# A change to a kernel

A Trainium2 kernel in raw Bass. Each change is traced through the code before it is run; then its result is given, and at the end why.

## The inputs

From the reference program:

~~~python
kernel_name = 'mk_adaln_d2_jaxref_r8_1b7aad'
~~~

The reference program's inputs, by name, type and shape:

~~~text
L0_attn_x: float32 [2, 1024, 128]
L0_attn_Wq: float32 [128, 128]
L0_attn_Wk: float32 [128, 128]
L0_attn_Wv: float32 [128, 128]
L0_ffn_cn_w1: float32 [128, 128]
L0_ffn_cn_b1: float32 [128]
L0_ffn_cn_w2: float32 [128, 64]
L0_ffn_cn_b2: float32 [64]
L0_ffn_cn_w3: float32 [64, 32]
L0_ffn_cn_b3: float32 [32]
L0_ffn_cn_w4: float32 [32, 1]
L0_ffn_cn_b4: float32 [1]
L0_ffn_gc_w1: float32 [128, 64]
L0_ffn_gc_b1: float32 [64]
L0_ffn_gc_w2: float32 [64, 32]
L0_ffn_gc_b2: float32 [32]
L0_ffn_gc_w3: float32 [32, 1]
L0_ffn_gc_b3: float32 [1]
L0_ffn_adaptive_range: float32 [1]
L0_c: float32 [2, 128]
L0_wmod: float32 [128, 768]
L1_attn_norm_w: float32 [2, 128]
L1_attn_in_proj_w: float32 [2, 512, 128]
L1_attn_conv_w: float32 [2, 256, 4]
L1_attn_conv_b: float32 [2, 256]
L1_attn_x_proj_w: float32 [2, 40, 256]
L1_attn_dt_w: float32 [2, 256, 8]
L1_attn_dt_b: float32 [2, 256]
L1_attn_A_log: float32 [2, 256, 16]
L1_attn_Dp: float32 [2, 256]
L1_attn_out_w: float32 [2, 128, 256]
L1_ffn_ln_gamma: float32 [128]
L1_ffn_ln_beta: float32 [128]
L1_ffn_router_w: float32 [128, 8]
L1_ffn_gate_up_w: float32 [8, 128, 1024]
L1_ffn_down_w: float32 [8, 512, 128]
L1_ffn_shared_gate_up_w: float32 [128, 256]
L1_ffn_shared_down_w: float32 [128, 128]
L1_c: float32 [2, 128]
L1_wmod: float32 [128, 768]
~~~

## The kernel

This version passes the check below. Parts that the changes do not touch are left out, as marked.

~~~python
from contextlib import ExitStack
from itertools import count
import numpy as np
import concourse.bass as bass
from concourse import mybir
F32 = mybir.dt.float32
BF16 = mybir.dt.bfloat16
U32 = mybir.dt.uint32
ALU = mybir.AluOpType
ACT = mybir.ActivationFunctionType
AX_X = mybir.AxisListType.X
P = 128
NB = 2
S = 1024
D = 128
TOK = NB * S
NT = TOK // P
TB = S // P
CH = 512
NC = TOK // CH
H, HD = 16, 8
BH = NB * H
DI, DS, DTR, KW = 256, 16, 8, 4
NBLK = DI // P
NL = 2
E, FF = 8, 512
FB = FF // P
EPS = 1e-5
BETA = 0.6
CPL_COLS = ("cn_b1", "cn_b2", "cn_b3", "cn_w4", "cn_b4", "gc_b1", "gc_b2", "gc_w3", "gc_b3", "adaptive_range")
_keys = count()
class Track:
    def __init__(self, ctx, nc, engine, name):
        self.engine = engine
        self.sem = ctx.enter_context(nc.semaphore(f"done_{name}"))
        self.n = 0
        self.key = next(_keys)
        self.seen = {}
    def __call__(self, instruction):
        instruction.then_inc(self.sem, 1)
        self.n += 1
        return (self.sem, self.n, self.key)
    def need(self, *marks):
        for mark in marks:
            if mark is None:
                continue
            sem, n, key = mark
            if self.seen.get(key, 0) < n:
                self.engine.wait_ge(sem, n)
                self.seen[key] = n
    def last(self):
        return (self.sem, self.n, self.key) if self.n else None
class Arrival:
    def __init__(self, ctx, nc, name):
        self.sem = ctx.enter_context(nc.semaphore(name))
        self.n = 0
        self.key = next(_keys)
    def __call__(self, instruction):
        instruction.then_inc(self.sem, 16)
        self.n += 16
    def mark(self):
        return (self.sem, self.n, self.key)
class Event:
    def __init__(self, ctx, nc, name, engine, before=0, credit=32):
        self.sem = ctx.enter_context(nc.semaphore(name))
        self.credit = credit
        engine.sem_inc(self.sem, credit - before)
    def __call__(self, instruction, by=1):
        instruction.then_inc(self.sem, by)
        return instruction
    def wait(self, engine, count):
        engine.wait_ge(self.sem, count + self.credit)
class Banks:
    def __init__(self, tensors):
        self.tensors = tensors
        self.free = [()] * len(tensors)
        self.at = 0
    def take(self, writer):
        k = self.at % len(self.tensors)
        self.at += 1
        writer.need(*self.free[k])
        return k, self.tensors[k]
    def release(self, k, *marks):
        self.free[k] = marks
def build(nc, A, out):
    ctx = ExitStack()
    with ctx:
        V = Track(ctx, nc, nc.vector, "vector")
        S_ = Track(ctx, nc, nc.scalar, "scalar")
        G = Track(ctx, nc, nc.gpsimd, "gpsimd")
        T = Track(ctx, nc, nc.tensor, "tensor")
        Q = Track(ctx, nc, nc.sync, "sync")
        K = Kernel(nc, ctx, A, out, V, S_, G, T, Q)
# ... lines 94 to 99 left out
class Kernel:
    def __init__(self, nc, ctx, A, out, V, S_, G, T, Q):
        self.nc, self.ctx, self.A, self.out = nc, ctx, A, out
        self.V, self.S, self.G, self.T, self.Q = V, S_, G, T, Q
        self.tracks = (V, S_, G, T)
        self.serial = 0
    def sb(self, scope, name, shape, dt=F32):
        return scope.enter_context(self.nc.sbuf_tensor(name, shape, dt))
    def banks(self, scope, name, n, dt=F32):
        return Banks([scope.enter_context(self.nc.psum_tensor(f"{name}{k}", [P, CH], dt)) for k in range(n)])
    def settle(self):
        for t in self.tracks + (self.Q,):
            t.need(*[o.last() for o in self.tracks])
    def constants(self):
        nc, A, ctx = self.nc, self.A, self.ctx
# ... lines 115 to 193 left out
    def rstd(self, ts, src, scale, *marks):
        nc, G = self.nc, self.G
        G.need(self.m_half, *marks)
        a = G(nc.gpsimd.tensor_scalar(self.ve[:, ts], src, scale, EPS, ALU.mult, ALU.add))
        G.need(a)
        return G(nc.gpsimd.tensor_tensor(self.rs[:, ts], self.ve[:, ts], self.half[:, ts], ALU.pow))
# ... lines 200 to 218 left out
    def parts(self):
        cuts = (0, TB, 3 * TB // 2, NT)
        return [(t, e, slice(at, to), at // TB) for t, e, at, to in
                zip((self.V, self.V, self.G), (self.nc.vector, self.nc.vector, self.nc.gpsimd), cuts, cuts[1:])]
    def add_gated(self, src, l, i, marks):
        done = []
        for eng, e, ts, b in self.parts():
            n = ts.stop - ts.start
            eng.need(*marks[ts])
            row = self.mrow[l][:, b, i:i + 1, :].to_broadcast([P, n, D])
            m = eng(e.tensor_tensor(src[:, ts, :], src[:, ts, :], row, ALU.mult))
            eng.need(m)
            done += [eng(e.tensor_tensor(self.X[:, ts, :], self.X[:, ts, :], src[:, ts, :], ALU.add))] * n
        return done
# ... lines 233 to 256 left out
    def attention(self):
        nc, A, V, S_, G, T, Q = self.nc, self.A, self.V, self.S, self.G, self.T, self.Q
        with ExitStack() as scope:
            sb = lambda n, s, d=F32: self.sb(scope, n, s, d)
            parts = nc.dram_tensor("qk_parts", (2, 3, BH, HD, S), BF16, kind="Internal").ap()
# ... lines 262 to 269 left out
            NS = 4
# ... lines 271 to 281 left out
            KR, KM = 96, 99
# ... lines 283 to 297 left out
            ring_mm = ev("ring_mm", nc.tensor, 33)
# ... lines 299 to 305 left out
            ND = 12
            ORDER = ("EBEBBQBEBEBOBQTBEBEBDBQBEBEBBQB", "EBEBBQBEBEBBQTBEBEBBQBEBEBOBQDB")
            SC = float(HD) ** -0.5
            def load(h, s):
                s2_mm.wait(nc.sync, 8 * (h - 3))
                for i in range(3):
                    loaded[s](nc.sync.dma_start(kp[s][24 * i:24 * i + 24, :],
                                                parts[1][:, bass.ds(h, 1)].rearrange("p a d t -> (p a) d t")), 16)
                    for j in range(3):
                        loaded[s](nc.sync.dma_start(qp[s][24 * i + 8 * j:24 * i + 8 * j + 8, :],
                                                    parts[0][i, bass.ds(h, 1)].rearrange("a d t -> (a d) t")), 16)
            normed = self.layer_norm(self.X, (self.in_x.mark(),) * NT)
            with ExitStack() as pre:
                ring = self.banks(pre, "pre_ps", 8)
                self.mod_cols(0, ring)
                rows = [self.mod_rows_of(0, ring)]
                ht = self.turn(ring, normed, lambda b: self.mcol[0][:, 1, b:b + 1],
                               lambda b: self.mcol[0][:, 0, b:b + 1], (self.m_col,))
                p = [self.sb(pre, f"part{i}", [P, 2, TOK], BF16) for i in range(3)]
                rest = self.sb(pre, "part_rest", [P, 2, TOK])
# ... lines 326 to 328 left out
                for c in range(NC):
                    cs = slice(c * CH, (c + 1) * CH)
                    T.need(ht[c])
                    for side in range(2):
                        k, ps = ring.take(T)
                        mm = T(nc.tensor.matmul(ps[:], w[:, side, :], self.HT[:, cs], start=True, stop=True))
                        S_.need(mm)
                        a = S_(nc.scalar.activation(p[0][:, side, cs], ps[:], ACT.Copy))
# ... lines 337 to 345 left out
                    if c % 2:
                        b = c // 2
                        for side in range(2):
                            Q.need(*wrote[side, c], *wrote[side, c - 1])
                            for i in range(3):
                                to_dram[b](nc.sync.dma_start(
                                    parts[side, i, b * H:(b + 1) * H].rearrange("h d t -> (h d) t"),
                                    p[i][:, side, b * S:(b + 1) * S]))
                    k, ps = ring.take(T)
                    for j in range(4):
                        tile = 4 * c + j
                        mm = nc.tensor.matmul(ps[:, j * P:(j + 1) * P], self.HT[:, tile * P:(tile + 1) * P],
                                              w[:, 2, :], start=True, stop=True)
                    mm = T(mm)
                    S_.need(mm)
# ... lines 361 to 374 left out
            sc1 = scope.enter_context(nc.psum_tensor("score_q", [P, 2, CH], F32))
            sc2 = scope.enter_context(nc.psum_tensor("score_k", [P, 2, 2, CH], F32))
            avp = scope.enter_context(nc.psum_tensor("av_ps", [P, 2, CH], F32))
            class Ring:
                PAIR = 2 * (2 * TB + 1)
                base, p = -33, 0
                def step(self):
                    g, bank = self.base + self.p, (self.p + self.odd) % 2
                    self.p += 1
                    ring_read.wait(nc.tensor, g - 1)
                    return g, bank
                def enter(self, base, odd):
                    self.base, self.p, self.odd = base, 0, odd
                def here(self):
                    return self.base + self.p
            ring = Ring()
            def max_score(h, s, turn, j):
                if j == 0:
                    loaded[s].wait(nc.tensor, 16 * ND * (turn + 1))
                    split.wait(nc.vector, 5 * (h - 1))
                qt, kh = j // 2, j % 2
                g, bank = ring.step()
                ring_mm(nc.tensor.matmul(sc1[:, bank, :], qp[s][0:KR, qt * P:(qt + 1) * P],
                                         kp[s][0:KR, kh * CH:(kh + 1) * CH], start=True, stop=True))
                ring_mm.wait(nc.vector, g + 1)
                ring_read(nc.vector.tensor_reduce(mx[s % 2][:, qt, kh:kh + 1], sc1[:, bank, :], AX_X, ALU.max))
            def max_part(h, s, k, start):
                z, o, e = mx[s % 2], ms[s % 2], nc.gpsimd
                if k:
                    split.wait(e, 5 * h + k)
                    if k == 1:
                        ring_mm.wait(e, start)
                else:
                    ring_read.wait(nc.vector, start)
                split((lambda: nc.vector.tensor_reduce(nm[:], z[:], AX_X, ALU.max, negate=True),
                       lambda: e.tensor_copy(o[:, 0, :], nm[:]),
                       lambda: e.tensor_tensor(nr[:], nm[:], o[:, 0, :], ALU.subtract),
                       lambda: e.tensor_copy(o[:, 1, :], nr[:]),
                       lambda: e.tensor_tensor(o[:, 2, :], nr[:], o[:, 1, :], ALU.subtract))[k]())
            def max_turn(h, s, turn):
                split.wait(nc.tensor, 5 * h + 5)
                g, bank = ring.step()
                mtp = sc1[:, bank, 0:64].bitcast(BF16)
                ring_mm(nc.tensor.transpose(mtp[0:3 * TB, :], ms[s % 2][:].rearrange("p a k -> p (a k)"),
                                            self.identb[:]))
                ring_mm.wait(nc.vector, g + 1)
                max_in[(s - 2) % NS].wait(nc.vector, 48 * ((turn if s >= 2 else turn - 1) + 1))
                ring_read(nc.vector.tensor_copy(mt[s % 2][:], mtp[0:3 * TB, :]))
                ring_read.wait(nc.sync, g + 1)
                for i in range(3):
                    max_in[s](nc.sync.dma_start(
                        qp[s][96 + i:97 + i, :].rearrange("a (k q) -> a k q", k=TB),
                        mt[s % 2][TB * i:TB * i + TB, :]), 16)
            def put_v(h, s):
                av_mm.wait(nc.gpsimd, 4 * (h - 1))
                v_put(nc.gpsimd.tensor_copy(va[s % 2][:, :, 16 * (s % 2):16 * (s % 2) + HD],
                                            vt[:, bass.ds(h, 1), :, :].rearrange("p a k d -> p (a k) d")))
            def exp_pair(h, s, turn, r):
# ... lines 433 to 436 left out
                for j in range(2):
                    mm = nc.tensor.matmul(sc2[:, r % 2, j, :], kp[s][0:KM, (kt + j) * P:(kt + j + 1) * P],
                                          qp[s][0:KM, qh * CH:(qh + 1) * CH], start=True, stop=True)
                s2_mm(mm)
                if r % 2 == 0:
# ... lines 442 to 445 left out
            def av_quad(h, s, u, pair):
                if u == 0:
                    v_put.wait(nc.tensor, h + 1)
                if s % 2 == 0 and u % 2 == 0:
                    divided.wait(nc.tensor, 2 * pair - 1 + u // 2)
                exped.wait(nc.tensor, 8 * h + 2 * u + 2)
                for j in range(4):
                    mm = nc.tensor.matmul(avp[32 * j:32 * j + 32, u // 2, :], va[s % 2][:, 4 * (u % 2) + j, :],
                                          pt[u % 2][:, j, :], start=(s % 2 == 0 and u % 2 == 0),
                                          stop=(s % 2 == 1 and u % 2 == 1))
                av_mm(mm)
            def av_evac(h, qh, pair):
                av_mm.wait(nc.scalar, 4 * h + 2 * qh + 2)
                out_mm.wait(nc.scalar, 2 * pair - 1 + qh)
                av_out(nc.scalar.activation(ot[qh][:], avp[:, qh, :], ACT.Copy))
            def out_rows(qh):
                return avp[:, qh, 0:P].rearrange("p (k c) -> p k c", c=32)
            def out_turn(pair, qh):
                av_out.wait(nc.tensor, 2 * pair + 1 + qh)
                for k in range(4):
                    mm = nc.tensor.matmul(out_rows(qh)[:, k, :], ot[qh][:, k * P:(k + 1) * P], sel[:],
                                          start=True, stop=True)
                out_mm(mm)
            def divide(pair, qh):
                res = out_rows(qh).rearrange("p k (a c) -> p k a c", a=2)
                divided.wait(nc.vector, 2 * pair - 1 + qh)
                out_mm.wait(nc.vector, 2 * pair + 1 + qh)
                recips(nc.vector.reciprocal(rc[qh][:], res[:, :, :, HD]))
                recips.wait(nc.vector, 2 * pair + 1 + qh)
                divided(nc.vector.tensor_tensor(
                    ox[:, bass.ds(2 * pair + 2, 2), 4 * qh:4 * qh + 4, :].rearrange("p a k d -> p k a d"),
                    res[:, :, :, 0:HD], rc[qh][:][:, :, :, None].to_broadcast([P, 4, 2, HD]), ALU.mult))
            def head(h, s, turn, pair, ahead=3):
# ... lines 479 to 484 left out
                for step in ORDER[s % 2]:
# ... lines 486 to 489 left out
                    elif step == "B":
                        if ahead >= 2:
                            max_score(h + 2, s2, t2, n)
                        if ahead >= 1 and n < 5:
                            max_part(h + 1, s1, n, start)
                    elif step == "T" and ahead >= 1:
                        max_turn(h + 1, s1, t1)
                    elif step == "Q" and n == 0:
                        av_quad(h - 1, s - 1, 3, pair - 1)
                        if s % 2 == 0:
# ... lines 500 to 521 left out
            LOOPS = BH // NS - 1
# ... lines 523 to 551 left out
    def coupling(self):
        nc, A, V, S_, G, T, Q = self.nc, self.A, self.V, self.S, self.G, self.T, self.Q
        with ExitStack() as scope:
# ... lines 555 to 580 left out
            U = self.HT
# ... lines 582 to 617 left out
            def twisted(c):
                k, ps = ring.take(T)
                turned[c] = k, ps, T(nc.tensor.matmul(ps[:], twist[:], U[:, c * CH:(c + 1) * CH],
                                                      start=True, stop=True))
            def couple(c):
                cs = slice(c * CH, (c + 1) * CH)
                b = c // 2
                k, ps, mm = turned[c]
                V.need(marks[c])
                m = V(nc.vector.tensor_scalar(cp[c][:], cp[c][:], alpha[:], beta[:, b:b + 1], ALU.mult, ALU.add))
                V.need(m, mm)
                m = V(nc.vector.tensor_tensor(cp[c][:], ps[:], cp[c][:], ALU.mult))
                ring.release(k, m)
                V.need(m)
                m = V(nc.vector.tensor_tensor(U[:, cs], U[:, cs], cp[c][:], ALU.add))
                ready[c] = (m,)
            def activate(k, ps, mm, func, dst, net_bias, scale=1.0):
                S_.need(mm)
                m = S_(nc.scalar.activation(dst[:], ps[:], func, bias=net_bias[:], scale=scale))
                ring.release(k, m)
                return m
            for cycle in range(3):
                marks = [None] * NC
                for c in range(NC):
                    k, ps = ring.take(T)
                    T.need(*ready[c])
                    mm = T(nc.tensor.matmul(ps[:], wt["cn_w1"][:], U[:, c * CH:(c + 1) * CH], start=True, stop=True))
                    marks[c] = activate(k, ps, mm, ACT.Gelu, h1[c], bs["cn", 1])
                if cycle == 0:
                    means = context(1, mean, g1, means)
                half = []
                for pair in range(2):
                    k, ps = ring.take(T)
                    for j in range(2):
                        T.need(marks[2 * pair + j])
                        mm = nc.tensor.matmul(ps[j * 64:j * 64 + 64, :], wt["cn_w2"][:], h1[2 * pair + j][:],
                                              start=True, stop=True)
                    half.append(activate(k, ps, T(mm), ACT.Gelu, h2[pair], bs["cn", 2]))
                twisted(0)
# ... lines 657 to 661 left out
                for c in range(NC):
                    rows = slice(c % 2 * 64, c % 2 * 64 + 64)
                    mm = nc.tensor.matmul(ps[c * 32:c * 32 + 32, :], wt["cn_w3x2"][rows, :], h2[c // 2][rows, :],
                                          start=True, stop=True)
                m = activate(k, ps, T(mm), ACT.Gelu, h3, bs["cn", 3])
                twisted(2)
# ... lines 668 to 670 left out
                for c in range(NC):
                    k, ps = ring.take(T)
                    rows = slice(c * 32, c * 32 + 32)
                    mm = T(nc.tensor.matmul(ps[:], wlast["cn"][rows, :], h3[rows, :], start=True, stop=True))
                    S_.need(*ready[c])
                    marks[c] = activate(k, ps, mm, ACT.Tanh, cp[c], blast["cn"], 0.5)
# ... lines 677 to 694 left out
    def mod_rows(self, dst, src, l, shift, marks):
        nc, V, G = self.nc, self.V, self.G
        done = []
        for eng, e, ts, b in self.parts():
            n = ts.stop - ts.start
            eng.need(self.m_row, *marks[ts])
            row = lambda i: self.mrow[l][:, b, i:i + 1, :].to_broadcast([P, n, D])
            m = eng(e.tensor_tensor(dst[:, ts, :], src[:, ts, :], row(shift + 1), ALU.mult))
            eng.need(m)
            done += [eng(e.tensor_tensor(dst[:, ts, :], dst[:, ts, :], row(shift), ALU.add))] * n
        return done
    def mamba(self):
        nc, A, V, S_, G, T, Q = self.nc, self.A, self.V, self.S, self.G, self.T, self.Q
        with ExitStack() as scope:
            sb = lambda n, s, d=F32: self.sb(scope, n, s, d)
            R2 = 2 * DS
            in_w = Arrival(scope, nc, "in_mamba")
            def load(name, shape, src, dt=F32):
                t = sb(name, shape, dt)
                in_w(nc.sync.dma_start(t[:], src))
                return t
            nw = load("norm_w", [P, NL], A["norm_w"])
            cb = load("conv_b", [P, NL, NBLK], A["conv_b"])
            cwc = load("conv_w", [P, NL, KW], A["conv_w_last"])
            dp = load("d_skip", [P, NL, NBLK], A["Dp"])
            am = load("a_log", [P, NL, NBLK, DS], A["A_log"])
            ow = load("out_w", [P, NBLK, NL, D], A["out_wT"])
            rowsel = load("row_ident", [3 * R2, R2], A["k_rows"])
            iw = sb("in_w", [P, NL, 2 * DI])
            csb = [sb(f"c_row{s}", [P, S]) for s in range(2)]
            cw = [csb[0][:].rearrange("p (j e) -> p j e", j=KW), sb("tap_w", [P, KW, DI])[:]]
            xw = sb("x_proj_w", [P, NBLK, NL, 3 * R2 + DTR])
            LOW = slice(3 * R2, 3 * R2 + DTR)
            dtw = sb("dt_w", [3 * R2 + DTR + 1, NL, DI])
            in_w(nc.scalar.dma_start(dtw[LOW], A["dt_wT"]))
            in_w(nc.scalar.dma_start(dtw[3 * R2 + DTR:], A["dt_b"]))
            for l in range(NL):
                in_w(nc.sync.dma_start(iw[:, l, :], A["in_wT"][l]))
                in_w(nc.scalar.dma_start(cw[l], A["conv_wT"][l:l + 1].to_broadcast([P, KW, DI])))
                in_w(nc.sync.dma_start(xw[:, :, l, LOW], A["xp_wT"][:, :, l, 0:DTR]))
                for r in range(3):
                    in_w(nc.sync.dma_start(xw[:, :, l, r * R2:(r + 1) * R2], A["xp_wT"][:, :, l, DTR:DTR + R2]))
            sel = sb("row_select", [3 * R2, R2, P], BF16)
            xm = sb("x_mamba", [P, NT, D])
            flat = sb("momentum", [P, NBLK * 2 * S])
            hp = flat[:, 0:NB * (S + KW - 1)].rearrange("p (b t) -> p b t", b=NB)
            xb = sb("x_inner", [P, NBLK, NB, S])
            zs = sb("silu_z", [P, NBLK, NB, S])
            delta = sb("delta", [P, NBLK, NB, S])
            du = sb("delta_x", [P, NBLK, NB, S])
            dr = sb("delta_low", [3 * R2 + DTR + 1, TOK])
            bcr = csb[1][0:3 * R2, 0:CH]
            bcm = sb("bc_mid", [3 * R2, CH], BF16)
            bc = sb("bc_parts", [3 * R2, TOK], BF16)
            ddiag = sb("d_diag", [P, NBLK, P])
            beta = sb("momentum_beta", [P, S])
            bsb = [sb(f"b_row{s}", [P, S]) for s in range(2)]
            da = [sb(f"decay{s}", [P, NBLK, S]) for s in range(2)]
            mi = [flat[:, s * NBLK * S:(s + 1) * NBLK * S].rearrange("p (k t) -> p k t", k=NBLK) for s in range(2)]
            hh = self.HT[:].rearrange("p (k t) -> p k t", k=NBLK)
            yp = [self.N[:].rearrange("p a d -> p (a d)").rearrange("p (k t) -> p k t", k=NBLK)]
            G.need(G(nc.gpsimd.memset(beta[:], BETA)))
            m_ones = G(nc.gpsimd.memset(dr[3 * R2:, :], 1.0))
            G.need(m_ones)
            normed = self.layer_norm(self.X)
# ... lines 760 to 764 left out
            V.need(in_w.mark(), m_a)
            for l in range(NL):
                m_taps = V(nc.vector.tensor_tensor(cw[l], cw[l],
                                                   iw[:, l:l + 1, 0:DI].to_broadcast([P, KW, DI]), ALU.mult))
            V(nc.vector.tensor_scalar(am[:].rearrange("p l k n -> p (l k n)"),
                                      am[:].rearrange("p l k n -> p (l k n)"), -1.0, None, ALU.mult))
            G.need(in_w.mark())
            G(nc.gpsimd.tensor_copy(sel[:], rowsel[:][:, :, None].to_broadcast([3 * R2, R2, P])))
            v = locals()
            for l in range(NL):
                with ExitStack() as pre:
                    ring = self.banks(pre, f"m{l}_ps", 4)
                    wide = Banks([pre.enter_context(nc.psum_tensor(f"m{l}_wide{k}", [P, S], F32)) for k in range(2)])
                    if l:
                        xm_ready = self.mamba_out(l - 1, ring, v, done)
                    rms = self.rms_stats(xm, xm_ready) if l else first_rms
                    self.mamba_inputs(l, ring, wide, v, xm_ready, rms)
                done = self.mamba_scan(l, v)
            with ExitStack() as post:
                xm_ready = self.mamba_out(NL - 1, self.banks(post, "m_out", 4), v, done)
                self.x_ready = self.add_gated(xm, 1, 2, xm_ready)
                self.settle()
    def rms_stats(self, xm, ready):
# ... lines 788 to 790 left out
        for c in range(NC):
# ... lines 792 to 794 left out
            V.need(a)
            a = V(nc.vector.tensor_reduce(ssq[:, ts], N[:, ts, :], AX_X, ALU.add))
            if c % 2:
                ts = slice(4 * c - 4, 4 * c + 4)
                roots.append(self.rstd(ts, ssq[:, ts], 1.0 / D, a))
        return roots
    def mamba_inputs(self, l, ring, wide, v, xm_ready, rms):
        nc, V, S_, G, T = self.nc, self.V, self.S, self.G, self.T
        xm, hp, xb, zs, delta, du, dr, bc = (v[n] for n in ("xm", "hp", "xb", "zs", "delta", "du", "dr", "bc"))
        iw, xw, cw, cb, dtw, nw, LOW = (v[n] for n in ("iw", "xw", "cw", "cb", "dtw", "nw", "LOW"))
        R2 = 2 * DS
        N = self.N
        V.need(*xm_ready)
# ... lines 808 to 815 left out
        V.need(v["in_w"].mark())
        ht = self.turn(ring, normed, lambda b: nw[:, l:l + 1], None, (v["in_w"].mark(),),
                       to=lambda c: hp[:, chunk[c][0], KW - 1 + chunk[c][1]:KW - 1 + chunk[c][1] + CH])
        T.need(v["in_w"].mark(), v["m_taps"], v["m_ones"], pads)
        conv, low, ws = {}, {}, {}
        for blk in range(NBLK):
            G(nc.gpsimd.tensor_scalar(v["ddiag"][:, blk, :], self.ident[:], v["dp"][:, l, blk:blk + 1], None, ALU.mult))
        def inner_last(c):
            b, off = chunk[c]
            blk = NBLK - 1
            xin = v["da"][b][:].rearrange("p k t -> p (k t)")
            acc = v["mi"][1][:, blk, (c % 2) * CH:(c % 2 + 1) * CH]
            k, ps = ring.take(T)
            S_.need(T(nc.tensor.matmul(ps[:], iw[:, l, blk * P:(blk + 1) * P],
                                       hp[:, b, KW - 1 + off:KW - 1 + off + CH], start=True, stop=True)))
            m = S_(nc.scalar.activation(xin[:, KW - 1 + off:KW - 1 + off + CH], ps[:], ACT.Copy))
            ring.release(k, m)
            V.need(m, conv[blk, c - 2] if c > 1 else None)
            m = V(nc.vector.tensor_scalar(acc, xin[:, off:off + CH], v["cwc"][:, l, 0:1], None, ALU.mult))
            for j in range(1, KW):
                V.need(m)
                m = V(nc.vector.scalar_tensor_tensor(out=acc, in0=xin[:, off + j:off + j + CH],
                                                     scalar=v["cwc"][:, l, j:j + 1], in1=acc,
                                                     op0=ALU.mult, op1=ALU.add))
            def finish():
                S_.need(m)
                conv[blk, c] = S_(nc.scalar.activation(xb[:, blk, b, off:off + CH], acc, ACT.Silu,
                                                       bias=cb[:, l, blk:blk + 1]))
            return finish
        def inner(c, blk):
            b, off = chunk[c]
            T.need(ht[c])
            k, ps = ring.take(T)
            for j in range(KW):
                mm = nc.tensor.matmul(ps[:], cw[l][:, j, blk * P:(blk + 1) * P], hp[:, b, off + j:off + j + CH],
                                      start=(j == 0), stop=(j == KW - 1))
            S_.need(T(mm))
            conv[blk, c] = S_(nc.scalar.activation(xb[:, blk, b, off:off + CH], ps[:], ACT.Silu,
                                                   bias=cb[:, l, blk:blk + 1]))
            ring.release(k, conv[blk, c])
        def gate(c):
            b, off = chunk[c]
            for blk in range(NBLK):
                k, ps = ring.take(T)
                mm = T(nc.tensor.matmul(ps[:], iw[:, l, DI + blk * P:DI + (blk + 1) * P],
                                        hp[:, b, KW - 1 + off:KW - 1 + off + CH], start=True, stop=True))
                S_.need(mm)
                ring.release(k, S_(nc.scalar.activation(zs[:, blk, b, off:off + CH], ps[:], ACT.Silu)))
        def project(c):
            b, off = chunk[c]
            cs = slice(c * CH, (c + 1) * CH)
            T.need(*[conv[blk, c] for blk in range(NBLK)])
            k, ps = ring.take(T)
            for blk in range(NBLK):
                mm = nc.tensor.matmul(ps[0:3 * R2 + DTR, :], xw[:, blk, l, :], xb[:, blk, b, off:off + CH],
                                      start=(blk == 0), stop=(blk == NBLK - 1))
            mm = T(mm)
            S_.need(mm)
            S_(nc.scalar.activation(dr[LOW, cs], ps[LOW, :], ACT.Copy))
            low[c] = S_.last()
            a = S_(nc.scalar.activation(bc[:, cs], ps[0:3 * R2, :], ACT.Copy))
            V.need(a)
            rest, mid = v["bcr"], v["bcm"]
            a = V(nc.vector.tensor_tensor(rest[:], ps[0:3 * R2, :], bc[:, cs], ALU.subtract))
            ring.release(k, a)
            V.need(a)
            a = V(nc.vector.tensor_copy(mid[:], rest[:]))
            V.need(a)
            V(nc.vector.tensor_copy(bc[R2:2 * R2, cs], mid[R2:2 * R2, :]))
            a = V(nc.vector.tensor_tensor(bc[2 * R2:, cs], rest[2 * R2:, :], mid[2 * R2:, :], ALU.subtract))
            V.need(a)
        def softplus(b):
            T.need(low[2 * b], low[2 * b + 1])
            for blk in range(NBLK):
                k, ps = wide.take(T)
                for c in range(2):
                    mm = nc.tensor.matmul(ps[:, c * CH:(c + 1) * CH], dtw[3 * R2:, l, blk * P:(blk + 1) * P],
                                          dr[3 * R2:, b * S + c * CH:b * S + (c + 1) * CH], start=True, stop=True)
                mm = T(mm)
                out, w = delta[:, blk, b, :], du[:, blk, b, :]
                S_.need(mm)
                a = S_(nc.scalar.activation(out, ps[:], ACT.Abs))
                S_.need(a)
                x_ = S_(nc.scalar.activation(out, out, ACT.Exp, scale=-1.0))
                V.need(x_)
                a = V(nc.vector.tensor_scalar(w, out, 1.0, None, ALU.add))
                V.need(a)
                a = V(nc.vector.scalar_tensor_tensor(out=out, in0=w, scalar=-1.0, in1=out,
                                                     op0=ALU.add, op1=ALU.subtract))
                V.need(a)
                a = V(nc.vector.scalar_tensor_tensor(out=out, in0=ps[:], scalar=0.0, in1=out,
                                                     op0=ALU.max, op1=ALU.subtract))
                wide.release(k, a)
                ws[blk, b] = a
        def delta_end(b):
            for blk in range(NBLK):
                out, w = delta[:, blk, b, :], du[:, blk, b, :]
                S_.need(ws[blk, b])
                ln = S_(nc.scalar.activation(w, w, ACT.Ln))
                V.need(ln, ws[blk, b])
                a = V(nc.vector.tensor_tensor(out, out, w, ALU.add))
                eng, e = (G, nc.gpsimd) if b == 0 else (V, nc.vector)
                eng.need(a, conv[blk, 2 * b], conv[blk, 2 * b + 1])
                eng(e.tensor_tensor(w, out, xb[:, blk, b, :], ALU.mult))
        for c in range(NC):
            finish = inner_last(c)
            inner(c, 0)
            finish()
            if c:
                project(c - 1)
            if c == 3:
                softplus(0)
        gate(0)
        project(3)
        delta_end(0)
        softplus(1)
        for c in range(1, NC):
            gate(c)
        up_to_here = (ws[0, 1], ws[1, 1], S_.last(), T.last(), G.last())
        delta_end(1)
        for t in (T, S_, G, V):
            t.need(*up_to_here)
    def mamba_out(self, l, ring, v, rows_left):
        nc, V, T = self.nc, self.V, self.T
        xm, zs, ow = (v[n] for n in ("xm", "zs", "ow"))
        done = []
        last_y = V.last()
        rows_left()
        for c in range(NC):
            if c == NC - NC // NB:
                T.need(last_y)
            k, ps = ring.take(T)
            for j in range(4):
# ... lines 949 to 952 left out
                                          ow[:, blk, l, :], start=(blk == 0), stop=(blk == NBLK - 1))
            mm = T(mm)
            V.need(mm)
            x4 = xm[:, 4 * c:4 * c + 4, :].rearrange("p k d -> p (k d)")
            m = V(nc.vector.tensor_tensor(x4, x4, ps[:], ALU.add))
            ring.release(k, m)
            done += [m] * 4
        return done
    def mamba_scan(self, l, v):
        nc, V, S_, G, T = self.nc, self.V, self.S, self.G, self.T
        with ExitStack() as scope:
            bps = scope.enter_context(nc.psum_tensor(f"b{l}", [P, S], F32))
            cps = scope.enter_context(nc.psum_tensor(f"c{l}", [P, S], F32))
            yps = scope.enter_context(nc.psum_tensor(f"y{l}", [P, NBLK, S], F32))
            ev = lambda n, e: Event(scope, nc, f"{n}{l}", e)
            b_mm, c_mm = ev("b_mm", nc.tensor), ev("c_mm", nc.tensor)
            b_out, c_out = ev("b_out", nc.scalar), ev("c_out", nc.scalar)
            decay, mom = ev("decay", nc.scalar), ev("mom", nc.gpsimd)
            vs, hs, ys = ev("v_scan", nc.vector), ev("h_scan", nc.vector), ev("y_mul", nc.vector)
            yg = ev("y_mul_g", nc.gpsimd)
            GC = 320
            ysum, gated = ev("y_sum", nc.tensor), ev("gated", nc.vector)
            xb, zs, delta, du, bc, sel = (v[n] for n in ("xb", "zs", "delta", "du", "bc", "sel"))
            am, bsb, csb, da, mi, hh, yp = (v[n] for n in ("am", "bsb", "csb", "da", "mi", "hh", "yp"))
            beta = v["beta"]
            def skip(b):
                gated.wait(nc.tensor, 2 * b)
                for blk in range(NBLK):
                    for c in range(2):
                        nc.tensor.matmul(yps[:, blk, c * CH:(c + 1) * CH], v["ddiag"][:, blk, :],
                                         xb[:, blk, b, c * CH:(c + 1) * CH], start=True, stop=False,
                                         skip_group_check=True)
            def gate(b):
                ysum.wait(nc.vector, DS * (b + 1))
                count = V if b == NB - 1 else gated
                for blk in range(NBLK):
                    count(nc.vector.tensor_tensor(zs[:, blk, b, :], zs[:, blk, b, :], yps[:, blk, :], ALU.mult))
            def rows(b, n):
                g = b * DS + n
                for ps, r, done, left in ((bps, n, b_mm, b_out), (cps, n + DS, c_mm, c_out)):
                    left.wait(nc.tensor, g)
                    for c in range(2):
                        mm = nc.tensor.matmul(ps[:, c * CH:(c + 1) * CH],
                                              sel[:, bass.ds(r, 1), :].rearrange("k a p -> k (a p)"),
                                              bc[:, b * S + c * CH:b * S + (c + 1) * CH], start=True, stop=True)
                    done(mm)
            def copies(b, n, s):
                g = b * DS + n
                b_mm.wait(nc.scalar, g + 1)
                mom.wait(nc.scalar, 2 * (g - 1))
                b_out(nc.scalar.activation(bsb[s][:], bps[:], ACT.Copy))
                c_mm.wait(nc.scalar, g + 1)
                ys.wait(nc.scalar, 2 * (g - 1))
                yg.wait(nc.scalar, g - 1)
                c_out(nc.scalar.activation(csb[s][:], cps[:], ACT.Copy))
                hs.wait(nc.scalar, 2 * (g - 1))
                for blk in range(NBLK):
                    decay(nc.scalar.activation(da[s][:, blk, :], delta[:, blk, b, :], ACT.Exp,
                                               scale=am[:, l, blk, bass.ds(n, 1)]))
            def products(b, n, s):
                g = b * DS + n
                b_out.wait(nc.gpsimd, g + 1)
                hs.wait(nc.gpsimd, 2 * (g - 1))
                for blk in range(NBLK):
                    mom(nc.gpsimd.tensor_tensor(mi[s][:, blk, :], du[:, blk, b, :], bsb[s][:], ALU.mult))
            def scans(b, n, s, opening=False):
                g = b * DS + n
                for blk in range(NBLK):
                    mom.wait(nc.vector, 2 * g + blk + 1)
# ... lines 1022 to 1030 left out
                c_out.wait(nc.vector, g + 1)
                ysum.wait(nc.vector, g)
                for blk, end in ((0, S), (1, GC)):
                    hs.wait(nc.vector, 2 * g + blk + 1)
                    ys(nc.vector.tensor_tensor(yp[0][:, blk, 0:end], hh[:, blk, 0:end], csb[s][:, 0:end], ALU.mult))
            def y_rest(b, n, s):
                g = b * DS + n
                c_out.wait(nc.gpsimd, g + 1)
                ysum.wait(nc.gpsimd, g)
                hs.wait(nc.gpsimd, 2 * g + 2)
                yg(nc.gpsimd.tensor_tensor(yp[0][:, 1, GC:], hh[:, 1, GC:], csb[s][:, GC:], ALU.mult))
            def sums(b, n, last=False):
                g = b * DS + n
                for blk in range(NBLK):
                    ys.wait(nc.tensor, 2 * g + blk + 1)
                    if blk:
                        yg.wait(nc.tensor, g + 1)
                    for c in range(2):
                        mm = nc.tensor.matmul(yps[:, blk, c * CH:(c + 1) * CH], self.ident[:],
                                              yp[0][:, blk, c * CH:(c + 1) * CH], start=False, stop=last,
                                              skip_group_check=True)
                ysum(mm)
            def state(b, n, s):
                peeled = isinstance(n, int)
                ahead = lambda k: divmod(b * DS + n + k, DS) if peeled else (b, n + k)
                if ahead(2)[0] < NB:
                    rows(*ahead(2))
                copies(b, n, s)
                if ahead(1)[0] < NB:
                    products(*ahead(1), 1 - s)
                opening = peeled and n == 0 and b > 0
                scans(b, n, s, opening)
                y_rest(b, n, s)
                if opening:
                    skip(b)
                sums(b, n, peeled and n == DS - 1)
            rows(0, 0)
            rows(0, 1)
            skip(0)
            products(0, 0, 0)
            for b in range(NB):
                first = 2 * min(b, 1)
                for n in range(first):
                    state(b, n, n % 2)
                with nc.Fori(0, DS // 2 - 1 - first // 2) as i:
                    for s in range(2):
                        state(b, 2 * i + first + s, s)
                for n in (DS - 2, DS - 1):
                    state(b, n, n % 2)
            gate(NB - 1)
        def rows_left():
            b_out.wait(nc.tensor, NB * DS)
            c_out.wait(nc.tensor, NB * DS)
            gated.wait(nc.tensor, 2 * (NB - 1))
        return rows_left
    def experts(self):
        nc, A, V, S_, G, T, Q = self.nc, self.A, self.V, self.S, self.G, self.T, self.Q
        with ExitStack() as scope:
            sb = lambda n, s, d=F32: self.sb(scope, n, s, d)
            in_w = Arrival(scope, nc, "in_experts")
            gam, bet = sb("ln_gamma", [P, 1]), sb("ln_beta", [P, 1])
# ... lines 1092 to 1109 left out
            act = [sb(f"hidden{i}", [P, FB, CH]) for i in range(2)]
            got = [Event(scope, nc, f"weights_in{s}", nc.sync) for s in range(2)]
            gu_mm = Event(scope, nc, "gu_mm", nc.tensor)
            clip, gate, hid = (Event(scope, nc, n, e) for n, e in
# ... lines 1114 to 1116 left out
            def fetch(e, s):
                dn_mm.wait(nc.sync, NC * (e - 1))
                got[s](nc.sync.dma_start(gu[s][:], A["gate_up_w"][bass.ds(e, 1)].rearrange("a d f -> (a d) f")), 16)
                got[s](nc.sync.dma_start(dn[s][:], A["down_w"][bass.ds(e, 1)].rearrange("a p k d -> (a p) k d")), 16)
            normed = self.layer_norm(self.X, self.x_ready)
            h_ready = self.mod_rows(hm, self.N, 1, 3, normed)
# ... lines 1123 to 1127 left out
            with ExitStack() as pre:
                ring = self.banks(pre, "moe_ps", 8)
                S_.need(in_w.mark())
                ht = self.turn(ring, normed, lambda b: gam[:], lambda b: bet[:], (in_w.mark(),))
                T.need(in_w.mark())
                hidden, opened = [None] * NC, []
                def shared_up(c):
                    cs = slice(c * CH, (c + 1) * CH)
                    T.need(ht[c])
                    kg, pg = ring.take(T)
                    mg = T(nc.tensor.matmul(pg[:], sgu[:, 0:P], self.HT[:, cs], start=True, stop=True))
                    ku, pu = ring.take(T)
                    mu = T(nc.tensor.matmul(pu[:], sgu[:, P:2 * P], self.HT[:, cs], start=True, stop=True))
                    V.need(mg, hidden[c - 2] if c > 1 else None)
                    m = V(nc.vector.tensor_scalar(gc[c % 2][:], pg[:], -10.0, 10.0, ALU.max, ALU.min))
                    ring.release(kg, m)
                    S_.need(m)
# ... lines 1145 to 1201 left out
            gups = scope.enter_context(nc.psum_tensor("gate_up_ps", [P, 3, 2, CH], F32))
            dps = scope.enter_context(nc.psum_tensor("down_ps", [P, 2, CH], F32))
            Q.need(m_zero)
            def step_up(u, i, s, c, f, kf, behind):
                st = FB * u + f
                if c == 0 and f == 0:
                    got[s].wait(nc.tensor, 32 * (i + 1))
                hid.wait(nc.tensor, st - behind)
                for j in range(2):
                    mm = nc.tensor.matmul(gups[:, kf, j, :], gu[s][:, j * FF + f * P:j * FF + (f + 1) * P],
                                          self.HT[:, c * CH:(c + 1) * CH], start=True, stop=True)
                gu_mm(mm)
                k2 = f % 2
                gu_mm.wait(nc.vector, st + 1)
                gate.wait(nc.vector, st - 1)
                clip(nc.vector.tensor_scalar(gc[k2][:], gups[:, kf, 0, :], -10.0, 10.0, ALU.max, ALU.min))
                clip.wait(nc.scalar, st + 1)
                hid.wait(nc.scalar, st - 1)
                gate(nc.scalar.activation(sg[k2][:], gc[k2][:], ACT.Silu))
            def step_hid(u, c, f, kf):
                st = FB * u + f
                gate.wait(nc.vector, st + 1)
                dn_mm.wait(nc.vector, u - 1)
                hid(nc.vector.tensor_tensor(act[c % 2][:, f, :], sg[f % 2][:], gups[:, kf, 1, :], ALU.mult))
            def down(u, s, c):
                hid.wait(nc.tensor, FB * (u + 1))
                summed.wait(nc.tensor, 4 * (u - 1))
                for j in range(4):
                    for f in range(FB):
                        mm = nc.tensor.matmul(dps[:, c % 2, j * P:(j + 1) * P], act[c % 2][:, f, j * P:(j + 1) * P],
                                              dn[s][:, f, :], start=(f == 0), stop=(f == FB - 1))
                dn_mm(mm)
            def add_up(u, e1, c):
                dn_mm.wait(nc.vector, u + 1)
                for j in range(4):
                    t = 4 * c + j
                    summed.wait(nc.vector, 4 * u)
                    summed(nc.vector.scalar_tensor_tensor(
                        out=acc[:, t, :], in0=dps[:, c % 2, j * P:(j + 1) * P],
                        scalar=comb[:, bass.ds(e1, 1), t], in1=acc[:, t, :], op0=ALU.mult, op1=ALU.add))
            def body(i, experts, fetch_next):
                k = 0
                late = None
                for s in range(2):
                    e = experts[s]
                    for c in range(NC):
                        u = NC * e + c
                        for f in range(FB):
                            step_up(u, i, s, c, f, k % 3, 1 if k < 2 else 2)
                            if late:
                                step_hid(*late)
                            late = (u, c, f, k % 3)
                            if f == 1:
                                down(u - 1, s if c else 1 - s, (c - 1) % NC)
                                add_up(u - 1, e + 1 if c else e, (c - 1) % NC)
                                if c == 0 and fetch_next[s]:
                                    fetch(e + 1, 1 - s)
                            k += 1
                step_hid(*late)
            fetch(0, 0)
            with nc.Fori(0, E // 2 - 1) as i:
                body(i, (2 * i, 2 * i + 1), (True, True))
            body(E // 2 - 1, (E - 2, E - 1), (True, False))
            u = NC * E - 1
            down(u, 1, NC - 1)
            add_up(u, E, NC - 1)
            summed.wait(nc.vector, 4 * NC * E)
            summed.wait(nc.gpsimd, 4 * NC * E)
            self.add_gated(acc, 1, 5, [None] * NT)
            self.settle()
    def store(self):
        nc, Q = self.nc, self.Q
        with ExitStack() as scope:
            stored = Arrival(scope, nc, "stored")
            for b in range(NB):
                stored(nc.sync.dma_start(self.out[b].rearrange("(k p) d -> p k d", p=P),
                                         self.X[:, b * TB:(b + 1) * TB, :]))
            nc.sync.wait_ge(stored.sem, stored.n)
_NAMES = ["WqT", "WkT", "WvT", "cn_w1", "cn_w2", "cn_w3", "cn_w4", "cn_b1", "cn_b2", "cn_b3", "cn_b4",
          "gc_w1", "gc_w2", "gc_w3", "gc_b1", "gc_b2", "gc_b3"]
def _layout(inputs):
    f = {k: np.ascontiguousarray(v) for k, v in inputs.items()}
    a = {"L0_attn_x": f["L0_attn_x"]}
    for l in range(2):
        a[f"cT{l}"] = f[f"L{l}_c"].T
        a[f"L{l}_wmod"] = f[f"L{l}_wmod"]
    for n in "qkv":
        a[f"W{n}T"] = f[f"L0_attn_W{n}"].T
    for n in ("cn_w1", "cn_w2", "gc_w1", "gc_w2"):
        a[n] = f[f"L0_ffn_{n}"]
    a["cn_w3x2"] = np.tile(f["L0_ffn_cn_w3"], (2, 1))
    a["cpl_cols"] = np.stack([np.resize(f[f"L0_ffn_{n}"], P) for n in CPL_COLS], axis=1)
    m = {k[8:]: f[k] for k in f if k.startswith("L1_attn_")}
    a["norm_w"] = m["norm_w"].T
    a["in_wT"] = m["in_proj_w"].transpose(0, 2, 1)
    a["conv_wT"] = m["conv_w"].reshape(NL, DI, KW).transpose(0, 2, 1)
    a["conv_b"] = m["conv_b"].reshape(NL, NBLK, P).transpose(2, 0, 1)
    a["xp_wT"] = m["x_proj_w"].transpose(2, 0, 1).reshape(NBLK, P, NL, DTR + 2 * DS).transpose(1, 0, 2, 3)
    a["conv_w_last"] = m["conv_w"].reshape(NL, NBLK, P, KW)[:, NBLK - 1].transpose(1, 0, 2)
    a["dt_wT"] = m["dt_w"].transpose(2, 0, 1)
    a["dt_b"] = m["dt_b"][None]
    a["A_log"] = m["A_log"].reshape(NL, NBLK, P, DS).transpose(2, 0, 1, 3)
    a["Dp"] = m["Dp"].reshape(NL, NBLK, P).transpose(2, 0, 1)
    a["out_wT"] = m["out_w"].transpose(2, 0, 1).reshape(NBLK, P, NL, D).transpose(1, 0, 2, 3)
    a["ln_gamma"] = f["L1_ffn_ln_gamma"][:, None]
    a["ln_beta"] = f["L1_ffn_ln_beta"][:, None]
    a["router_w"] = f["L1_ffn_router_w"]
    a["gate_up_w"] = f["L1_ffn_gate_up_w"]
    a["down_w"] = f["L1_ffn_down_w"].reshape(E, FB, P, D).transpose(0, 2, 1, 3)
    a["shared_gate_up_w"] = f["L1_ffn_shared_gate_up_w"]
    a["shared_down_w"] = f["L1_ffn_shared_down_w"]
    eye = np.eye(P, dtype=np.float32)
    a["k_ident"] = eye
    a["k_groupsum"] = np.tile(np.eye(32, dtype=np.float32), (4, 1))
    twist = np.zeros((P, P), np.float32)
    for to, frm, sign in ((0, 2, 1.0), (1, 3, -1.0), (2, 0, -1.0), (3, 1, 1.0)):
        twist[32 * frm + np.arange(32), 32 * to + np.arange(32)] = sign
    a["k_twist"] = twist
    a["k_rows"] = np.tile(np.eye(2 * DS, dtype=np.float32), (3, 1))
    a["k_iota"] = np.tile(np.arange(E, dtype=np.float32), (P, 1))
    return {k: np.ascontiguousarray(v) for k, v in a.items()}
def kernel(**inputs):
    import concourse.bacc as bacc
    from concourse.bass_utils import run_bass_kernel_spmd
    nc = bacc.Bacc("TRN2", target_bir_lowering=False, num_devices=1)
    arrays = _layout(inputs)
    args = {n: nc.dram_tensor(f"in_{n}", a.shape, mybir.dt.from_np(a.dtype), kind="ExternalInput").ap()
            for n, a in arrays.items()}
    out = nc.dram_tensor("out", (NB, S, D), F32, kind="ExternalOutput").ap()
    build(nc, args, out)
    r = run_bass_kernel_spmd(nc, [{f"in_{n}": a for n, a in arrays.items()}], core_ids=[0])
    return r.results[0]["out"]
~~~

## The check

Each version is built for the chip and then run in the instruction-level simulator with its race detector on. The run must end, and the outputs must be finite and agree with the reference within bounds. A version can fail by a data race, a semaphore race, a deadlock, NaN or inf, wrong values, a read of memory that it has not written, or a refusal by the build. The simulator fills memory that was never written with NaN and refuses most reads of bytes that still belong to an earlier tile.

## Change 1, to the kernel above

~~~diff
--- before.py
+++ after.py
@@ -399,14 +399,13 @@
                 ring_mm.wait(nc.vector, g + 1)
                 ring_read(nc.vector.tensor_reduce(mx[s % 2][:, qt, kh:kh + 1], sc1[:, bank, :], AX_X, ALU.max))
             def max_part(h, s, k, start):
-                z, o, e = mx[s % 2], ms[s % 2], nc.gpsimd
+                z, o, e = mx[s % 2], ms[s % 2], nc.vector
                 if k:
                     split.wait(e, 5 * h + k)
-                    if k == 1:
-                        ring_mm.wait(e, start)
                 else:
-                    ring_read.wait(nc.vector, start)
-                split((lambda: nc.vector.tensor_reduce(nm[:], z[:], AX_X, ALU.max, negate=True),
+                    ring_read.wait(e, start)
+                    ring_mm.wait(e, start)
+                split((lambda: e.tensor_reduce(nm[:], z[:], AX_X, ALU.max, negate=True),
                        lambda: e.tensor_copy(o[:, 0, :], nm[:]),
                        lambda: e.tensor_tensor(nr[:], nm[:], o[:, 0, :], ALU.subtract),
                        lambda: e.tensor_copy(o[:, 1, :], nr[:]),
@@ -728,12 +727,10 @@
             dtw = sb("dt_w", [3 * R2 + DTR + 1, NL, DI])
             in_w(nc.scalar.dma_start(dtw[LOW], A["dt_wT"]))
             in_w(nc.scalar.dma_start(dtw[3 * R2 + DTR:], A["dt_b"]))
+            in_w(nc.sync.dma_start(iw[:], A["in_wT"]))
+            in_w(nc.sync.dma_start(xw[:], A["xp_wT"]))
             for l in range(NL):
-                in_w(nc.sync.dma_start(iw[:, l, :], A["in_wT"][l]))
                 in_w(nc.scalar.dma_start(cw[l], A["conv_wT"][l:l + 1].to_broadcast([P, KW, DI])))
-                in_w(nc.sync.dma_start(xw[:, :, l, LOW], A["xp_wT"][:, :, l, 0:DTR]))
-                for r in range(3):
-                    in_w(nc.sync.dma_start(xw[:, :, l, r * R2:(r + 1) * R2], A["xp_wT"][:, :, l, DTR:DTR + R2]))
             sel = sb("row_select", [3 * R2, R2, P], BF16)
             xm = sb("x_mamba", [P, NT, D])
             flat = sb("momentum", [P, NBLK * 2 * S])
@@ -920,11 +917,11 @@
         for c in range(NC):
             finish = inner_last(c)
             inner(c, 0)
+            if c == 3:
+                softplus(0)
             finish()
             if c:
                 project(c - 1)
-            if c == 3:
-                softplus(0)
         gate(0)
         project(3)
         delta_end(0)
@@ -971,6 +968,7 @@
             vs, hs, ys = ev("v_scan", nc.vector), ev("h_scan", nc.vector), ev("y_mul", nc.vector)
             yg = ev("y_mul_g", nc.gpsimd)
             GC = 320
+            whole = ev("y_whole", nc.tensor)
             ysum, gated = ev("y_sum", nc.tensor), ev("gated", nc.vector)
             xb, zs, delta, du, bc, sel = (v[n] for n in ("xb", "zs", "delta", "du", "bc", "sel"))
             am, bsb, csb, da, mi, hh, yp = (v[n] for n in ("am", "bsb", "csb", "da", "mi", "hh", "yp"))
@@ -983,9 +981,12 @@
                                          xb[:, blk, b, c * CH:(c + 1) * CH], start=True, stop=False,
                                          skip_group_check=True)
             def gate(b):
-                ysum.wait(nc.vector, DS * (b + 1))
                 count = V if b == NB - 1 else gated
                 for blk in range(NBLK):
+                    if blk == 0:
+                        whole.wait(nc.vector, b + 1)
+                    else:
+                        ysum.wait(nc.vector, DS * (b + 1))
                     count(nc.vector.tensor_tensor(zs[:, blk, b, :], zs[:, blk, b, :], yps[:, blk, :], ALU.mult))
             def rows(b, n):
                 g = b * DS + n
@@ -1049,6 +1050,8 @@
                         mm = nc.tensor.matmul(yps[:, blk, c * CH:(c + 1) * CH], self.ident[:],
                                               yp[0][:, blk, c * CH:(c + 1) * CH], start=False, stop=last,
                                               skip_group_check=True)
+                    if last and blk == 0:
+                        whole(mm)
                 ysum(mm)
             def state(b, n, s):
                 peeled = isinstance(n, int)
@@ -1277,8 +1280,6 @@
                 stored(nc.sync.dma_start(self.out[b].rearrange("(k p) d -> p k d", p=P),
                                          self.X[:, b * TB:(b + 1) * TB, :]))
             nc.sync.wait_ge(stored.sem, stored.n)
-_NAMES = ["WqT", "WkT", "WvT", "cn_w1", "cn_w2", "cn_w3", "cn_w4", "cn_b1", "cn_b2", "cn_b3", "cn_b4",
-          "gc_w1", "gc_w2", "gc_w3", "gc_b1", "gc_b2", "gc_b3"]
 def _layout(inputs):
     f = {k: np.ascontiguousarray(v) for k, v in inputs.items()}
     a = {"L0_attn_x": f["L0_attn_x"]}
@@ -1293,10 +1294,11 @@
     a["cpl_cols"] = np.stack([np.resize(f[f"L0_ffn_{n}"], P) for n in CPL_COLS], axis=1)
     m = {k[8:]: f[k] for k in f if k.startswith("L1_attn_")}
     a["norm_w"] = m["norm_w"].T
-    a["in_wT"] = m["in_proj_w"].transpose(0, 2, 1)
+    a["in_wT"] = m["in_proj_w"].transpose(2, 0, 1)
     a["conv_wT"] = m["conv_w"].reshape(NL, DI, KW).transpose(0, 2, 1)
     a["conv_b"] = m["conv_b"].reshape(NL, NBLK, P).transpose(2, 0, 1)
-    a["xp_wT"] = m["x_proj_w"].transpose(2, 0, 1).reshape(NBLK, P, NL, DTR + 2 * DS).transpose(1, 0, 2, 3)
+    xp = m["x_proj_w"].transpose(2, 0, 1).reshape(NBLK, P, NL, DTR + 2 * DS).transpose(1, 0, 2, 3)
+    a["xp_wT"] = np.concatenate([xp[..., DTR:]] * 3 + [xp[..., :DTR]], axis=-1)
     a["conv_w_last"] = m["conv_w"].reshape(NL, NBLK, P, KW)[:, NBLK - 1].transpose(1, 0, 2)
     a["dt_wT"] = m["dt_w"].transpose(2, 0, 1)
     a["dt_b"] = m["dt_b"][None]
~~~

### Trace

**Step 1. The hunks.**
- (a) `max_part`: all five parts run on `nc.vector`. `ring_mm.wait(e, start)` moves from k == 1 to k == 0. Touches `mx`, `ms`, `nm`, `nr`, `split`.
- (b) `iw` and `xw` are each loaded by one DMA.
- (c) `softplus(0)` moves ahead of `finish()` and `project(2)` at c == 3.
- (d) New event `whole`, on the last block-0 matmul of a batch. `gate` waits on it for blk 0 and on `ysum` for blk 1.
- (e) `_NAMES` is removed.
- (f) `in_wT` and `xp_wT` get new host layouts.

**Step 2. (a) Same-engine dependences.** Does every chained part still wait for its producer? k = 1 waits `split` at 5h+1, k = 2 at 5h+2, k = 3 at 5h+3 and k = 4 at 5h+4. Each value is reached by the part just before it. For head 1 the k = 0 part lifts `split` from 5 to 6, and k = 1 waits for 6. The Trainium skill's VectorE page warns that a DVE read after write needs a semaphore even on one queue; `split.wait(e, 5 * h + k)` supplies it.

**Step 3. (a) Reuse across heads.** Can `nm` be overwritten while the previous head's k = 1 or 2 reads it? In head h the first "B" runs `max_score(h+2, ..., 0)`, which waits `split` at 5(h+1) on Vector; that covers all parts of head h. Only then does `max_part(h+1, 0)` write `nm`. With `ahead` below 2 that wait is absent, but `max_turn` of the earlier head made Tensor wait 5h+5 and Vector wait `ring_mm` at g+1. Closed. The same waits stop `mx` of head h+2 from overwriting what k = 0 of head h reads.

**Step 4. (a) `ms` against the transpose.** The part k = 1 writes `ms[s % 2]`, which the transpose of two heads before read. The guard was `ring_mm >= start` at k = 1; it now stands at k = 0 of the same head with the same value, on the queue that later runs k = 1. The guard precedes the write, so the order holds.

**Step 5. (a) Deadlock.** Can `ring_mm >= start` at k = 0 block Vector ahead of a read that Tensor needs? The line before waits `ring_read >= start`, and each printed `ring_read` increment follows `ring_mm.wait(nc.vector, g + 1)`. So `ring_mm` has reached start whenever `ring_read` has, and the new wait adds nothing that can block. The `split` waits on Vector name only increments already emitted on Vector. `max_turn` waits 5h+5 on Tensor after all five parts are emitted. The call sites at the ramp are partly left out; the counts per head are unaltered.

**Step 6. (a) Operands and GpSimd.** All operands are SBUF `nm`, `nr` and `o`, fp32 or bf16, printed as whole tiles or free-dimension slices; the instructions are copy and subtract, legal on Vector. GpSimd loses its `split` and `ring_mm` waits. Did `put_v` lean on them? It overwrites `va[s % 2]` after `av_mm` at 4(h-1), its own guard. For h = 2 that is 4, the four quads of head 0. The writes of `vt` lie in lines left out, and nothing printed makes a `split` wait their guard.

**Step 7. (b), (f) Layouts.** `in_proj_w` is [NL, 2·DI, D]. `transpose(2, 0, 1)` gives [128, 2, 512], the shape of `iw`. Old `iw[p, l, e]` was w[l, e, p]; the new one is the same. For `xw`, the last axis is `[DTR:]` three times, 3·32 = 96, then `[:DTR]`, 8: a total of 104 = 3·R2 + DTR. Columns 0:32, 32:64 and 64:96 hold B and C, and 96:104 is `LOW`, as the old slices had it. The shape [128, 2, 2, 104] matches.

**Step 8. (b) Completion.** `Arrival` adds 16 to `n` per DMA, so marks taken after all loads need the full sum. `V.need(in_w.mark(), m_a)` and Tensor's need in `mamba_inputs` both come after. With the total required, early engine increments of another DMA cannot satisfy the wait. Closed.

**Step 9. (c) Inputs of `softplus(0)`.** At c == 3, `project(0)` and `project(1)` have been emitted, at c = 1 and c = 2. So `low[0]` and `low[1]` exist and cover `dr[LOW, 0:1024]`. The ones row is covered by `m_ones`. `project(2)` writes columns 1024:1536 of `dr`, outside the read.

**Step 10. (c) Queues and aliasing.** Tensor now runs both `inner` groups, `softplus`, `project(2)`. Scalar runs Copy, Silu, two Abs and Exp pairs, then `finish`. Vector runs the conv taps, then the softplus operations. `finish` needs m from taps already queued ahead; the Vector softplus needs Exp ahead of `finish`. No cycle. Softplus writes `delta` and `du`. The taps use `mi[1]` block 1, flat elements from 3072, and `da`; there is no overlap. `wide` has two tensors for two takes. In layer 1, are `du` reads by the old scan finished? Vector passed `ysum` at 32 in `gate(1)`, which follows every momentum product. Closed.

**Step 11. (d) Counts.** `sums(0, 15, True)` puts `whole` on the block-0 matmul of c = 1, count 1; `sums(1, 15, True)` makes 2. `gate(0)` waits 1 and `gate(1)` waits 2. In a middle trip `last` is False, so `whole` stays. `ysum(mm)` still takes the block-1 matmul, a different instruction, and stays at 32 in all. Tensor matmuls complete in program order, so the c = 0 half is covered.

**Step 12. (d) Bank conflict.** Vector may read `yps[:, 0, :]` while Tensor writes `yps[:, 1, :]`. Each block is 1024 fp32 = 4096 bytes, two whole 2 KiB banks. The Trainium skill's PSUM page makes collisions a matter of bank and quadrant; the banks differ. `skip(1)` waits `gated` at 2 before overwriting either block.

**Step 13. (d) Liveness and later readers.** Block 0 needs `ys` at 2g+1; block 1 needs `ys` at 2g+2 and `yg` at g+1. All are emitted before `gate(1)`, on Vector or GpSimd, and wait on nothing from `gate`. The call of `gate(0)` lies in lines left out; an opening scan follows `sums(0, 15)`, whose increments are already queued. `mamba_out` takes `V.last()` after both multiplies of `gate(1)`.

**Step 14. (e)** No printed line uses `_NAMES`, and it lists keys such as `cn_w3` that `_layout` never puts in `a`, so indexing the arrays by it would already fail.

**Step 15. Weighing.** No fault was found. The riskiest access is the early Vector read of `yps` block 0 beside Tensor's block-1 sums; `whole.wait(nc.vector, b + 1)` and the separate banks close it. Next is the `ms` overwrite, closed by `ring_mm.wait(e, start)`. The left-out call sites leave a small doubt. The forecast is a pass.

Verdict before the run: it passes the check (chance of passing: 89 in 100).

### Result

The version passed the check.

## Why change 1 passed

A near version failed with a semaphore race:

~~~text
SemaphoreRace: DVE (I-4288) waits for semaphore $142 y_whole0 >= 33, which can be met by PE (I-4249) (incremented it to 33) and also by PE (I-4254) (incremented it to 34): on hardware the wait may pass after either.
~~~

From that version to this one:

~~~diff
--- before.py
+++ after.py
@@ -400,12 +400,11 @@
                 ring_read(nc.vector.tensor_reduce(mx[s % 2][:, qt, kh:kh + 1], sc1[:, bank, :], AX_X, ALU.max))
             def max_part(h, s, k, start):
-                z, o, e = mx[s % 2], ms[s % 2], nc.gpsimd
+                z, o, e = mx[s % 2], ms[s % 2], nc.vector
                 if k:
                     split.wait(e, 5 * h + k)
-                    if k == 1:
-                        ring_mm.wait(e, start)
                 else:
-                    ring_read.wait(nc.vector, start)
-                split((lambda: nc.vector.tensor_reduce(nm[:], z[:], AX_X, ALU.max, negate=True),
+                    ring_read.wait(e, start)
+                    ring_mm.wait(e, start)
+                split((lambda: e.tensor_reduce(nm[:], z[:], AX_X, ALU.max, negate=True),
                        lambda: e.tensor_copy(o[:, 0, :], nm[:]),
                        lambda: e.tensor_tensor(nr[:], nm[:], o[:, 0, :], ALU.subtract),
@@ -985,5 +984,8 @@
                 count = V if b == NB - 1 else gated
                 for blk in range(NBLK):
-                    whole.wait(nc.vector, NBLK * b + blk + 1)
+                    if blk == 0:
+                        whole.wait(nc.vector, b + 1)
+                    else:
+                        ysum.wait(nc.vector, DS * (b + 1))
                     count(nc.vector.tensor_tensor(zs[:, blk, b, :], zs[:, blk, b, :], yps[:, blk, :], ALU.mult))
             def rows(b, n):
@@ -1049,9 +1051,7 @@
                                               yp[0][:, blk, c * CH:(c + 1) * CH], start=False, stop=last,
                                               skip_group_check=True)
-                    if last and blk < NBLK - 1:
+                    if last and blk == 0:
                         whole(mm)
                 ysum(mm)
-                if last:
-                    whole(nc.tensor.nop())
             def state(b, n, s):
                 peeled = isinstance(n, int)
~~~

The easiest place to break was the early read of `yps` in `gate`. `whole` is incremented only by `whole(mm)`, attached to the last block-0 matmul of a batch. With credit 32 it reaches 33, then 34. Block 1 waits on `ysum`, attached to the last block-1 matmul.

The near version also added `whole(nc.tensor.nop())`, so one batch gave two increments. Its message matches `gate(0)`, block 0: `y_whole0 >= 33` could be met by I-4249 or I-4254, which are likely the block-0 matmul and the nop. The deciding rule is in the Trainium skill's PSUM page: a nop runs on the sequencer, which waits only for earlier work to be dispatched, so its increment does not signal completion. On a chip the nop could release the multiply before the sums land (not run).

The new version leaves one increment per batch. The second cannot overtake the first wait: `skip(1)` holds Tensor at `gated.wait(nc.tensor, 2 * b)`, value 2, which both multiplies of `gate(0)` must supply. The same wait keeps `ysum` from reaching 17 before the `ysum` wait for 16 in `gate(0)` has passed. Blocks 0 and 1 occupy different banks, two each, so the overlap is no PSUM collision.

The trace in hindsight. The forecast was right. Steps 11 and 12 decided it: the increments sit on matmuls, the counts are 1 and 2, the banks differ, and `skip(1)` waits for 2. Neither step asked whether two increments could meet one wait, the near version's fault, though the facts that close it stand there.

Step 13 is false in "wait on nothing from `gate`": in batch 1, `ys` and `yg` for g = 17 wait for `ysum` at 17, which Tensor reaches only after `skip(1)` has had `gated` at 2 from `gate(0)`. No cycle follows, since `gate(0)` itself waits only for batch 0, and nothing queued ahead of it on Vector or ahead of `skip(1)` on Tensor needs anything from `gate(0)`.

Steps 5, 6 and 13 left doubts about unseen call sites and writes of `vt`; the run settles them for the checker.

To carry over. When a reader is released by a partial result on a PSUM accumulator, check that the increments which its wait counts beyond the credit sit on the producing matmul or a later one, not on a trailing nop with no wait for the matmul and no drain before it, and that the next increment is ordered after the reader's wait or after the increments which that wait counts.
